# Two attention layers with layer norms, then a routed expert MLP

A Trainium2 kernel in raw Bass, and a series of changes to it. Each change is traced through the code, then its result is given.

Each engine runs its own block, and hand-written semaphores order the blocks. SP stages three bf16 parts of queries and keys through DRAM scratch into `QA` and `KA`. For each query block and group of four heads, TensorE writes `scores` to PSUM banks 0 to 3, ScalarE exponentiates them into `Pr`, and `values` accumulates into bank 4 (`acc`), which VectorE copies out in `evac` before the transpose and `norm`. GpSimd cuts the diagonal blocks, copies `V` into `vring` for the looped groups and for the step just before them, and shares the expert products with VectorE. The second layer's projections and the expert MLP run as side work in banks 6 and 7 between attention steps, and `general` computes an exact row maximum only where a flag says that the cheap softmax shift is not safe.

## The inputs

The reference program's inputs, by name, type and shape:

~~~text
L0_attn_x: float32 [1, 2048, 128]
L0_attn_q_proj_weight: float32 [128, 128]
L0_attn_k_proj_weight: float32 [128, 128]
L0_attn_v_proj_weight: float32 [128, 128]
L0_attn_o_proj_weight: float32 [128, 128]
L0_ffn_ln1_w: float32 [128]
L0_ffn_ln1_b: float32 [128]
L0_ffn_w_qkv: float32 [128, 384]
L0_ffn_w_proj: float32 [128, 128]
L0_ffn_ln2_w: float32 [128]
L0_ffn_ln2_b: float32 [128]
L0_ffn_gate_w: float32 [128, 8]
L0_ffn_gate_b: float32 [8]
L0_ffn_w1: float32 [8, 128, 512]
L0_ffn_w2: float32 [8, 512, 128]
~~~

## The kernel

This version passes the check below. Parts that the changes do not touch are left out, as marked.

~~~python
from contextlib import ExitStack
import numpy as np
import concourse.bass as bass
from concourse import mybir
ALU = mybir.AluOpType
ACT = mybir.ActivationFunctionType
AX = mybir.AxisListType
F32 = mybir.dt.float32
BF16 = mybir.dt.bfloat16
U32 = mybir.dt.uint32
I32 = mybir.dt.int32
S = 2048
D = 128
H = 16
DK = D // H
E = 8
HID = 4 * D
EPS = 1e-5
THETA = 10000.0
P = 128
NP = 3
ROWS = NP * NP * DK
SHIFT_ROW = 96
KR = SHIFT_ROW + 1
BLK = 512
NB = S // BLK
TB = BLK // P
G = 4
HG = H // G
SCALE = float(1.0 / np.sqrt(DK))
VW = DK + 1
NSUB = 64
RING = 4
UNDER = 64.0 / SCALE
SPAN = 124.0 / SCALE
WSLOTS = 3
PSLOTS = 4
SIDE_FIRST, SIDE_LAST = 18, 30
UNROLLED = 2
def steps_of(causal, qb):
    return TB * (qb + 1) if causal else S // P
def first_step(causal, qb):
    return sum(G * steps_of(causal, b) for b in range(qb))
def ring_steps(causal, qb):
    return sum(1 + (G - UNROLLED) * steps_of(causal, b) for b in range(qb))
def pre_step(c):
    n, steps = 2 * TB * E, SIDE_LAST + 1 - SIDE_FIRST
    return next(k for k in range(steps) if n * (k + 1) // steps >= (c + 1) * E) + SIDE_FIRST - S // P
def build(nc, xT_d, x_d, wa_d, wo_d, wqkv_d, wproj_d, ln1w_d, ln1b_d, ln2w_d, ln2b_d, gw_d, gb_d,
          w1_d, w2_d, cos_d, sin_d, ident_d, blk_d, cmask_d, iota_d, out_d):
    ctx = ExitStack()
    with ctx:
        def sb(name, shape, dt=F32):
            return ctx.enter_context(nc.sbuf_tensor(name, shape, dt))
        def sem(name):
            return ctx.enter_context(nc.semaphore(name))
        KA = sb("key_rows", [P, H * S], BF16)
        QA = sb("query_rows", [P, 2 * H * BLK], BF16)
        parts = sb("parts", [P, 4 * NP * BLK], BF16)
        q3 = parts[:, 0:2 * NP * BLK].rearrange("p (s j t) -> p s j t", s=2, j=NP)
        k3 = parts[:, 2 * NP * BLK:].rearrange("p (s j t) -> p s j t", s=2, j=NP)
        wring = parts[:, :].bitcast(F32).rearrange("p (s e n) -> p s e n", s=WSLOTS, e=E)
        V = sb("values", [P, (S // P) * H * VW])
        vring = sb("values_ring", [P, RING, HG, VW])
        Pr = sb("probs", [P, 2, HG, BLK])
        xn = sb("x_rows", [P, S // P, D])
# ... lines 67 to 127 left out
        k_scratch = nc.dram_tensor("k_scratch", (2, NP, DK, H, S), BF16, kind="Internal").ap()
        q_scratch = nc.dram_tensor("q_scratch", (2, NP, DK, H, S), BF16, kind="Internal").ap()
        ps = ctx.enter_context(nc.psum_tensor("ps", [P, 8, BLK], F32))
        acc, psT = ps[:, 4, :], ps[:, 5, :]
        psT4 = psT.rearrange("p (i d) -> p i d", i=TB)
        ps6, ps7 = ps[:, 6, :], ps[:, 7, :]
# ... lines 134 to 139 left out
        A = {}
        for a in (1, 2):
            s = {}
            for n in ("q_proj", "k_proj", "v_proj", "q_taken", "k_taken", "v_taken", "q_split", "k_split",
                      "sq_q", "sq_k", "nk_mm", "nk_max", "kdiag", "kmb_mm", "nq_mm", "nq_taken",
                      "shift", "shiftT", "negc", "ok", "ok_mm", "flag", "final",
                      "S", "exp", "pv", "v", "evac", "recip", "pt", "norm", "post_t", "post_e", "post_p",
                      "post_x"):
                s[n] = sem(f"a{a}_{n}")
            for n in ("gen_s", "gen_f", "gen_d"):
                s[n] = [sem(f"a{a}_{n}{b}") for b in range(NB)]
            for n in ("k_rows", "q_rows"):
                s[n] = [sem(f"a{a}_{n}{b}") for b in range(2)]
            s["c_row"] = sem(f"a{a}_c_row")
            A[a] = s
        dg_seen = sem("dg_seen")
        A[1]["dg"] = sem("a1_cut")
        k_early = sem("k_rows_early")
        z, zT, hTs, kbd, low_mm, low_taken, v_moved = (
            sem(n) for n in ("a2_z", "a2_zT", "a2_hT", "k_blockdiag_set", "low_mm", "low_taken", "v_moved"))
# ... lines 160 to 165 left out
        Vv = V[:, :].rearrange("p (k h w) -> p k h w", h=H, w=VW)
        kaf, qaf = KA[:, :].bitcast(F32), QA[:, :].bitcast(F32)
        block = ctx.enter_context(nc.Block())
        @block.sync
        def _(sp):
# ... lines 171 to 186 left out
            def to_scratch(p3, scratch, b):
                sp.dma_start(scratch[:, :, :, b * BLK:(b + 1) * BLK].rearrange("j d h t -> (d h) j t"), p3
                             ).then_inc(scratch_out, 16)
                parts_out[0] += 16
            def scratch_written():
                sp.wait_ge(scratch_out, parts_out[0])
            def key_rows(a, heads, t0, t1, done):
                src = k_scratch[a - 1].rearrange("j d h t -> (j d) h t")
                for i in range(NP):
                    for j in range(NP):
                        r = (i * NP + j) * DK
                        sp.dma_start(KAv[r:r + DK, heads, t0:t1], src[i * DK:(i + 1) * DK, heads, t0:t1]
                                     ).then_inc(done, 16)
            def query_rows(a, b):
                src = q_scratch[a - 1, :, :, :, b * BLK:(b + 1) * BLK].rearrange("j d h t -> (j d) h t")
                for i in range(NP):
                    r = i * NP * DK
                    sp.dma_start(QAv[r:r + NP * DK, b % 2, :, :], src).then_inc(A[a]["q_rows"][b % 2], 16)
            def shift_row(a, b):
                sp.wait_ge(A[a]["final"], b + 1)
                sp.dma_start(QAv[SHIFT_ROW:SHIFT_ROW + 1, b % 2, :, :], negf[:, :]).then_inc(A[a]["c_row"], 16)
            def slot_free(a, b):
                if b >= 2:
                    sp.wait_ge(A[a]["S"], 2 * first_step(a == 1, b - 1))
                elif a == 2:
                    sp.wait_ge(A[1]["S"], 2 * first_step(True, NB - 1 + b))
            sp.wait_ge(init, 3)
            for b in range(NB):
                sp.wait_ge(A[1]["q_split"], b + 1)
                to_scratch(q3[:, b % 2], q_scratch[0], b)
                sp.wait_ge(A[1]["k_split"], b + 1)
                to_scratch(k3[:, b % 2], k_scratch[0], b)
                scratch_written()
                key_rows(1, slice(0, H), b * BLK, (b + 1) * BLK, A[1]["k_rows"][b % 2])
                if b < 2:
                    query_rows(1, b)
            shift_row(1, 0)
            for qb in range(1, NB):
                if qb >= 2:
                    slot_free(1, qb)
                    query_rows(1, qb)
                shift_row(1, qb)
                sp.wait_ge(A[2]["q_split"], qb)
                to_scratch(q3[:, (qb - 1) % 2], q_scratch[1], qb - 1)
                sp.wait_ge(A[2]["k_split"], qb)
                to_scratch(k3[:, (qb - 1) % 2], k_scratch[1], qb - 1)
            scratch_written()
            slot_free(2, 0)
            query_rows(2, 0)
            last = NB - 1
            for g in range(G):
                sp.wait_ge(A[1]["S"], 2 * (first_step(True, last) + (g + 1) * steps_of(True, last)))
                key_rows(2, slice(g * HG, (g + 1) * HG), 0, last * BLK, k_early)
            sp.wait_ge(A[2]["q_split"], NB)
            to_scratch(q3[:, last % 2], q_scratch[1], last)
            sp.wait_ge(A[2]["k_split"], NB)
            to_scratch(k3[:, last % 2], k_scratch[1], last)
            scratch_written()
            key_rows(2, slice(0, H), last * BLK, S, A[2]["k_rows"][0])
            query_rows(2, 1)
            shift_row(2, 0)
            def expert_weights(n):
                b, c = n // (2 * TB), n % (2 * TB)
                if n >= WSLOTS:
                    sp.wait_ge(m_mm, (n - WSLOTS + 1) * E)
                u = slice(c % TB * P, (c % TB + 1) * P)
                src = w1_d[:, :, u] if c < TB else w2_d[:, u, :]
                sp.dma_start(wring[:, n % WSLOTS], src.rearrange("e p n -> p e n")).then_inc(ld_m[n % WSLOTS], 16)
            def rows_out(b):
                sp.wait_ge(m_out, b + 1)
                sp.dma_start(out_d[b * BLK:(b + 1) * BLK, :].rearrange("(i p) d -> p i d", p=P), zb[:, :, :]
                             ).then_inc(m_done, 16)
            sp.wait_ge(low_mm, S // P)
            for n in range(WSLOTS):
                expert_weights(n)
            for qb in range(1, NB + 1):
                if qb < NB:
                    if qb >= 2:
                        slot_free(2, qb)
                        query_rows(2, qb)
                    shift_row(2, qb)
                for n in range(2 * TB):
                    n += (qb - 1) * 2 * TB + WSLOTS
                    if n < NB * 2 * TB:
                        expert_weights(n)
                rows_out(qb - 1)
            sp.wait_ge(m_done, 16 * NB)
        @block.tensor
        def _(pe):
            def mm(out, l, r, start=True, stop=True):
                return nc.tensor.matmul(out, l, r, start=start, stop=stop, skip_group_check=True)
            def turned(out, rows, m=P):
                for i in range(TB):
                    last = nc.tensor.transpose(out[0:m, i * P:(i + 1) * P], rows(i), ident[:, :])
                return last
            def project1(b):
                s = A[1]
# ... lines 284 to 293 left out
            def project2(b):
                s = A[2]
                pe.wait_ge(hTs, b + 1)
                mm(ps6, wqkv[:, 0:D], hT[:, :]).then_inc(s["q_proj"], 1)
                mm(ps7, wqkv[:, D:2 * D], hT[:, :]).then_inc(s["k_proj"], 1)
            def project2_values(b):
                s = A[2]
                pe.wait_ge(s["q_taken"], b + 1)
                for i in range(TB):
                    last = mm(ps[:, 6, i * D:(i + 1) * D], hT[:, i * P:(i + 1) * P], wqkv[:, 2 * D:3 * D])
                last.then_inc(s["v_proj"], 1)
            def key_norms(a, b):
                s = A[a]
                if a == 1 and b == 0:
                    pe.wait_ge(init, 3)
                pe.wait_ge(s["sq_k"], b + 1)
# ... lines 310 to 312 left out
            def key_bound(a, n, t):
                s = A[a]
                pe.wait_ge(s["kdiag"], n)
                mm(ps[:, 7, 0:H], onesf[0:H, :], kdg[:, :]).then_inc(s["kmb_mm"], 1)
# ... lines 317 to 327 left out
                if t == 0:
                    pe.wait_ge(kbd, 1)
                pe.wait_ge(A[2]["nq_taken"], b + 1)
                pe.wait_ge(low_taken, t)
                for c in range(H * NSUB // BLK):
                    last = mm(ps[:, 6 + c, :], q3[:, b % 2, 0, i * P:(i + 1) * P], kblk[:, c * BLK:(c + 1) * BLK])
                last.then_inc(low_mm, 1)
            def shift_turn(a, b, n):
                s = A[a]
                pe.wait_ge(s["shift"], n)
                turned(ps7, lambda i: shf[:, b * TB + i, :], H).then_inc(s["shiftT"], 1)
            def count_ok(a, n):
                s = A[a]
                pe.wait_ge(s["ok"], n)
                mm(ps[0:1, 6, 0:1], oks[:, 1:2], onesf[:, 0:1]).then_inc(s["ok_mm"], 1)
            def general(a, qb, base):
                s = A[a]
                f = (a - 1) * NB + qb
                pe.wait_ge(s["flag"], qb + 1 if a == 1 else 1)
                bad = pe.value_load(flags[0:1, f:f + 1], min_val=0, max_val=P)
                with pe.If(bad != 0):
                    pe.wait_ge(s["q_rows"][qb % 2], 16 * NP * (qb // 2 + 1))
                    pe.wait_ge(s["exp"], 2 * base + 2)
                    with pe.Fori(0, H) as h:
                        for i in range(TB):
                            nk = qb * BLK + (i + 1) * P if a == 1 else S
                            pe.wait_ge(s["gen_f"][qb], h * TB + i + 1)
                            for c in range(0, nk, BLK):
                                n = min(BLK, nk - c)
                                last = mm(ps[:, c // BLK, 0:n],
                                          QA[0:ROWS, bass.ds(h * BLK + (qb % 2) * H * BLK + i * P, P)],
                                          KA[0:ROWS, bass.ds(h * S + c, n)])
                            last.then_inc(s["gen_s"][qb], 1)
                    pe.wait_ge(s["gen_f"][qb], H * TB + 1)
                    turned(ps7, lambda i: mnat[:, i, :], H).then_inc(s["gen_s"][qb], 1)
            def scores(s, slot, g, kt_at, t, lo):
                for p in range(2):
                    pe.wait_ge(s["exp"], 2 * t + p + 1)
                    for hh in range(2):
                        h = g * HG + 2 * p + hh
                        last = mm(ps[:, 2 * p + hh, lo:BLK], KA[0:KR, bass.ds(h * S + kt_at, P)],
                                  QA[0:KR, bass.ds(h * BLK + slot * H * BLK + lo, BLK - lo)])
                    last.then_inc(s["S"], 1)
            def values(a, step, n):
                s = A[a]
                t, i, lo = step["t"], step["i"], step["lo"]
                if step["ring"] is not None:
                    pe.wait_ge(s["v"], step["ring"])
                pe.wait_ge(s["exp"], 2 * t + 4)
                if step["cut"] is not None:
                    pe.wait_ge(s["dg"], step["cut"])
                if step["start"] and not (isinstance(n, int) and n == 0):
                    pe.wait_ge(s["evac"], n)
                for hh in range(HG):
                    w = vring[:, i, hh, :] if step["ring"] is not None else Vv[:, step["kt"], step["g"] * HG + hh, :]
                    last = mm(acc[32 * hh:32 * hh + VW, lo:BLK], w, Pr[:, i % 2, hh, lo:BLK],
                              start=step["start"], stop=step["stop"])
                last.then_inc(s["pv"], 1)
            def turn(a, n):
                s = A[a]
                pe.wait_ge(s["evac"], n + 1)
                turned(psT, lambda i: accs[:, i * P:(i + 1) * P]).then_inc(s["pt"], 1)
            def post_turn(a, qb):
                s = A[a]
                pe.wait_ge(s["norm"], G * (qb + 1))
                turned(ps6, lambda i: att[:, i, :]).then_inc(s["post_t"], 1)
            def post_project(a, qb):
                s = A[a]
                pe.wait_ge(s["post_e"], qb + 1)
                for i in range(TB):
                    last = mm(ps[:, 7, i * D:(i + 1) * D], attT[:, i * P:(i + 1) * P], (wo if a == 1 else wproj)[:, :])
                last.then_inc(s["post_p"], 1)
            def z_turn(b):
                pe.wait_ge(z, b + 1)
                turned(ps6, lambda i: zb[:, i, :]).then_inc(zT, 1)
            def m_turn(b):
                pe.wait_ge(m_z, b + 1)
                turned(ps6, lambda i: zb[:, i, :]).then_inc(m_zT, 1)
            def m_gate(b):
                pe.wait_ge(m_h, b + 1)
                for i in range(TB):
                    last = mm(ps[:, 7, i * E:(i + 1) * E], hT[:, i * P:(i + 1) * P], gw[:, :])
                last.then_inc(m_g, 1)
            def m_onehot(b):
                pe.wait_ge(m_oh, b + 1)
                turned(ps7, lambda i: oh[:, i, :], E).then_inc(m_ohT, 1)
            def m_masks(b, e0, e1):
                pe.wait_ge(m_ohTs, b + 1)
                for e in range(e0, e1):
                    pe.wait_ge(m_ms, b * E + max(0, e - 1))
                    mm(ps[:, 6 + e % 2, :], esel[:, e * P:(e + 1) * P], ohT[:, :]).then_inc(m_mk, 1)
# ... lines 419 to 437 left out
            def m_back(b):
                pe.wait_ge(m_yT, b + 1)
                turned(ps7, lambda i: yT[:, i * P:(i + 1) * P]).then_inc(m_yn, 1)
            def group(a, qb, g, n, pending, side):
                s = A[a]
                causal = a == 1
                T = steps_of(causal, qb)
                t0 = first_step(causal, qb) + g * T
                full = qb if causal else NB
                looped = not isinstance(g, int)
                ring0 = ring_steps(causal, qb) + 1 + (g - UNROLLED) * T if looped else None
                pos = [0]
                g_last = not looped and g == UNROLLED - 1
                def step(kb, i, diag, opening):
                    nonlocal pending
                    lo = i * P if diag else 0
                    at = kb * TB + i
                    scores(s, qb % 2, g, kb * BLK + i * P, t0 + at, lo)
                    if pending is not None:
                        values(a, pending, n)
                    pending = dict(t=t0 + at, i=i, lo=lo, g=g, kt=at, ring=ring0 + at + 1 if looped else None,
                                   cut=n * TB + i + 1 if diag else None, start=opening and i == 0, stop=False)
                    if opening and i == 2 and not (isinstance(n, int) and n == 0):
                        turn(a, n - 1)
                    for f in side.get(pos[0], ()):
                        f()
                    pos[0] += 1
                def steps(kb, diag, opening):
                    for i in range(TB):
                        step(kb, i, diag, opening)
                steps(0, full == 0, True)
                if full > 1:
# ... lines 470 to 475 left out
                    else:
                        for kb in range(1, full):
                            steps(kb, False, False)
                if causal and full > 0:
                    steps(full, True, False)
                return last_step(a, qb, g) if g_last else dict(pending, stop=True)
            def last_step(a, qb, g):
                causal = a == 1
                T = steps_of(causal, qb)
                return dict(t=first_step(causal, qb) + (g + 1) * T - 1, i=TB - 1, lo=(TB - 1) * P if causal else 0,
                            ring=ring_steps(causal, qb) + 1 + (g + 1 - UNROLLED) * T,
                            cut=(G * qb + g + 1) * TB if causal else None, start=False, stop=True)
            def attention(a, side):
                causal = a == 1
                s = A[a]
                general(a, 0, 0)
                pending = None
                for qb in range(NB):
                    base, T = first_step(causal, qb), steps_of(causal, qb)
                    if causal:
                        pe.wait_ge(s["k_rows"][qb % 2], 16 * NP * NP * (qb // 2 + 1))
                    elif qb == 0:
                        pe.wait_ge(k_early, 16 * NP * NP * G)
                        pe.wait_ge(s["k_rows"][0], 16 * NP * NP)
                        pe.wait_ge(v_moved, 1)
                    pe.wait_ge(s["q_rows"][qb % 2], 16 * NP * (qb // 2 + 1))
                    pe.wait_ge(s["c_row"], 16 * (qb + 1))
                    todo = side(qb)
                    for g in range(UNROLLED):
                        here = {p - g * T: f for p, f in todo.items() if g * T <= p < (g + 1) * T}
                        if g == 1 and qb + 1 < NB:
                            general(a, qb + 1, base + T)
                        pending = group(a, qb, g, G * qb + g, pending, here)
                    with pe.Fori(UNROLLED, G) as g:
                        group(a, qb, g, G * qb + g, last_step(a, qb, g - 1), {})
                    pending = last_step(a, qb, G - 1)
                values(a, pending, 0)
                turn(a, G * NB - 1)
            def side1(qb):
# ... lines 515 to 521 left out
            def side2(qb):
# ... lines 523 to 527 left out
                for e in range(0, E, 2):
                    todo[13 + e // 2] = [lambda e=e: m_masks(b, e, e + 2)]
                first, last, n = SIDE_FIRST, SIDE_LAST, 2 * TB * E
                cuts = [n * k // (last + 1 - first) for k in range(last + 2 - first)]
                for k in range(last + 1 - first):
# ... lines 533 to 571 left out
        def _(act):
            def exps(a, t, i, lo):
                s = A[a]
                act.wait_ge(s["pv"], t + 3)
                for p in range(2):
                    act.wait_ge(s["S"], 2 * t + p + 1)
                    nc.scalar.activation(Pr[:, i % 2, 2 * p:2 * p + 2, lo:BLK], ps[:, 2 * p:2 * p + 2, lo:BLK],
                                         ACT.Exp, scale=SCALE).then_inc(s["exp"], 1)
            def group(a, qb, g, side):
# ... lines 581 to 583 left out
                def steps(kb, diag):
                    for i in range(TB):
                        exps(a, t0 + kb * TB + i, i, i * P if diag else 0)
                        if isinstance(kb, int):
                            for f in side.get(kb * TB + i, ()):
                                f()
                if full and isinstance(g, int) and side:
                    for kb in range(full):
                        steps(kb, False)
                elif full:
                    with act.Fori(0, full) as kb:
                        steps(kb, False)
                if causal:
                    steps(full, True)
            def pre_copy(b, c):
                act.wait_ge(m_mm, b * 2 * TB * E + (c + 1) * E)
                if c == 0 and b:
                    pass
                nc.scalar.activation(hid[:, c, :], ps[:, 6 + c % 2, :], ACT.Copy).then_inc(m_xh, 1)
            def tanh(b, c):
                act.wait_ge(m_arg, b * TB + c + 1)
                nc.scalar.activation(tg[:, c % 2, :], tg[:, c % 2, :], ACT.Tanh,
                                     scale=float(np.sqrt(2.0 / np.pi))).then_inc(m_tanh, 1)
# ... lines 607 to 634 left out
            tanh(b, TB - 1)
        @block.gpsimd
        def _(pool):
            chain = [0]
            def link(ins):
                chain[0] += 1
                ins.then_inc(pch, 1)
                pool.wait_ge(pch, chain[0])
            def split_k(b):
                s = A[1]
                pool.wait_ge(s["k_taken"], b + 1)
                if b >= 2:
                    pool.wait_ge(s["k_rows"][b % 2], 16 * NP * NP * (b // 2))
                link(nc.gpsimd.tensor_tensor(ka[:, :], ka[:, :], kr[:, :], ALU.add))
                kk = k3[:, b % 2]
                link(nc.gpsimd.tensor_copy(kk[:, 0, :], ka[:, :]))
                if b:
                    pool.wait_ge(s["nk_mm"], b)
                nc.gpsimd.tensor_tensor(sq[:, 1, :], ka[:, :], ka[:, :], ALU.mult).then_inc(s["sq_k"], 1)
                pool.wait_ge(s["sq_k"], b + 1)
                link(nc.gpsimd.tensor_tensor(ka[:, :], ka[:, :], kk[:, 0, :], ALU.subtract))
                link(nc.gpsimd.tensor_copy(kk[:, 1, :], ka[:, :]))
                nc.gpsimd.tensor_tensor(kk[:, 2, :], ka[:, :], kk[:, 1, :], ALU.subtract).then_inc(s["k_split"], 1)
            def cut(t, i):
                s = A[1]
                pool.wait_ge(s["exp"], 2 * t + 4)
                pool.sem_inc(dg_seen, 1)
                at = Pr[:, i % 2, :, i * P:(i + 1) * P]
                nc.gpsimd.affine_select(out=at, in_=at, compare_op=ALU.is_ge, fill=0.0, base=0,
                                        pattern=[[0, HG], [1, P]], channel_multiplier=-1).then_inc(s["dg"], 1)
            def group(a, qb, g, ring):
                s = A[a]
                causal = a == 1
                full = qb if causal else NB
                t0 = first_step(causal, qb) + g * steps_of(causal, qb)
                def copy_in(kb, i):
                    t = t0 + kb * TB + i
                    pool.wait_ge(s["pv"], t + 1)
                    nc.gpsimd.tensor_copy(
                        vring[:, i, :, :],
                        V[:, bass.ds((kb * TB + i) * H * VW + g * HG * VW, HG * VW)].rearrange(
                            "p (h w) -> p h w", h=HG)).then_inc(s["v"], 1)
                def steps(kb, diag):
                    for i in range(TB):
                        if ring:
                            copy_in(kb, i)
                        if diag:
                            cut(t0 + kb * TB + i, i)
                if full and ring:
                    with pool.Fori(0, full) as kb:
                        steps(kb, False)
                if causal:
                    steps(full, True)
                if not ring and g == UNROLLED - 1:
                    copy_in(steps_of(causal, qb) // TB - 1, TB - 1)
            def products(b, k0, k1):
                for k in range(k0, k1):
                    n = b * 2 * TB * E + k
                    if n % 2 == 0:
                        continue
                    c, e = k // E, k % E
                    if k == 1:
                        pool.wait_ge(m_ms, (b + 1) * E)
                    if n >= PSLOTS:
                        pool.wait_ge(m_mm, n - PSLOTS + 1)
                    if c >= TB:
                        pool.wait_ge(m_hid, b * TB + c - TB + 1)
                    nc.gpsimd.tensor_tensor(prod[:, n % PSLOTS, :], hT[:, :] if c < TB else hid[:, c - TB, :],
                                            ms[:, e, :], ALU.mult).then_inc(m_pp, 1)
            link(nc.gpsimd.memset(qaf[64:P, :], 0.0))
            link(nc.gpsimd.memset(V[:, :], 1.0))
            nc.gpsimd.memset(oks[:, :], 0.0).then_inc(init, 1)
            for a in (1, 2):
                pool.sem_inc(A[a]["pv"], RING)
                pool.sem_inc(A[a]["exp"], 2)
            for b in range(NB):
                split_k(b)
            for b in range(NB):
                pool.wait_ge(A[1]["v_taken"], b + 1)
            for a in (1, 2):
                causal = a == 1
                if a == 2:
                    pool.wait_ge(A[1]["pv"], RING + first_step(True, NB))
                    pool.wait_ge(A[2]["v_taken"], NB)
                    nc.gpsimd.tensor_copy(Vv[:, :, :, 0:DK], v2).then_inc(v_moved, 1)
                    pool.wait_ge(v_moved, 1)
                for qb in range(NB):
                    if not causal and qb:
                        products(qb - 1, 0, 2 * TB * E)
                    for g in range(UNROLLED):
                        group(a, qb, g, False)
                    with pool.Fori(UNROLLED, G) as g:
                        group(a, qb, g, True)
            products(NB - 1, 0, 2 * TB * E)
        @block.vector
        def _(dve):
            chain = [0]
            def link(ins):
                chain[0] += 1
                ins.then_inc(dch, 1)
                dve.wait_ge(dch, chain[0])
            tt, ts, copy = nc.vector.tensor_tensor, nc.vector.tensor_scalar, nc.vector.tensor_copy
            def mark(ins, s, n):
                ins.then_inc(s, 1)
                dve.wait_ge(s, n)
            def rsqrt(y, v, h, t, turns):
                link(ts(y.bitcast(I32), v.bitcast(I32), -0.5, 1597463007.0, ALU.mult, ALU.add))
                link(ts(h, v, -0.5, None, ALU.mult))
                for _ in range(turns):
                    link(tt(t, y, y, ALU.mult))
                    link(tt(t, t, h, ALU.mult))
                    link(nc.vector.scalar_tensor_tensor(out=y, in0=t, scalar=1.5, in1=y, op0=ALU.add, op1=ALU.mult))
            def layernorm(dst, src):
                for i in range(TB):
                    ins = nc.vector.bn_stats(st[:, i, :], src[:, i, :])
                link(ins)
                for i in range(TB):
                    ins = nc.vector.bn_aggr(mv[:, i, :], st[:, i, :])
                link(ins)
                v, y, h, t = (nw[:, n, :] for n in range(4))
# ... lines 755 to 759 left out
            def cut_in_parts(work, p3, square):
                link(copy(p3[:, 0, :], work))
                link(tt(square, work, work, ALU.mult))
                link(tt(work, work, p3[:, 0, :], ALU.subtract))
                link(copy(p3[:, 1, :], work))
                return tt(p3[:, 2, :], work, p3[:, 1, :], ALU.subtract)
            def split1(b):
# ... lines 767 to 776 left out
                if b >= 2:
                    dve.wait_ge(s["k_rows"][b % 2], 16 * NP * NP * (b // 2))
                if b:
                    dve.wait_ge(s["nq_mm"], b)
# ... lines 781 to 784 left out
            def take_key_norms(a, b):
                s = A[a]
                dve.wait_ge(s["nk_mm"], b + 1)
                mark(nc.vector.tensor_reduce(kmx[:, (b > 0):(b > 0) + 1], ps[0:H, 7, :], AX.X, ALU.max),
                     s["nk_max"], b + 1)
                if b:
                    link(tt(kmx[:, 0:1], kmx[:, 0:1], kmx[:, 1:2], ALU.max))
            def spread_key_norms(a, n):
                s = A[a]
                ts(kdg[:, :], ident[0:H, 0:H], kmx[:, 0:1], 1.03, ALU.mult, ALU.mult).then_inc(s["kdiag"], 1)
                dve.wait_ge(s["kmb_mm"], n)
                link(copy(kmb[:, :], ps[:, 7, 0:H]))
# ... lines 797 to 804 left out
            def shift(a, b0, b1, n):
# ... lines 806 to 813 left out
                link(tt(u, u, w[0], ALU.mult))
                mark(nc.vector.scalar_tensor_tensor(out=c, in0=u, scalar=-UNDER, in1=lo, op0=ALU.add, op1=ALU.max),
                     s["shift"], n)
                link(tt(u, u, lo, ALU.subtract))
                link(nc.vector.scalar_tensor_tensor(out=u, in0=q2, scalar=1e-10, in1=u, op0=ALU.mult, op1=ALU.max))
                link(nc.vector.scalar_tensor_tensor(out=u, in0=km, scalar=1e-10, in1=u, op0=ALU.mult, op1=ALU.max))
                link(ts(u, u, SPAN, None, ALU.is_le))
                link(nc.vector.tensor_reduce(oks[:, 0:1], u, AX.XY, ALU.min))
                ts(oks[:, 1:2], oks[:, 0:1], -1.0, 1.0, ALU.mult, ALU.add).then_inc(s["ok"], 1)
            def take_shift(a, b, n):
                s = A[a]
                dve.wait_ge(s["shiftT"], n)
                mark(ts(negc[:, b * BLK:(b + 1) * BLK], ps[0:H, 7, :], -1.0, None, ALU.mult), s["negc"], n)
            def take_ok(a, b0, b1, n):
                s = A[a]
                f = (a - 1) * NB
                dve.wait_ge(s["ok_mm"], n)
                mark(copy(flags[0:1, f + b0:f + b1], ps[0:1, 6, 0:1].to_broadcast([1, b1 - b0])), s["flag"], n)
            def general(a, qb):
                s = A[a]
                f = (a - 1) * NB + qb
                if qb:
                    dve.wait_ge(s["c_row"], 16 * qb)
                elif a == 2:
                    dve.wait_ge(A[1]["c_row"], 16 * NB)
                bad = dve.value_load(flags[0:1, f:f + 1], min_val=0, max_val=P)
                with dve.If(bad != 0):
                    dve.sem_inc(s["gen_f"][qb], 1)
                    with dve.Fori(0, H) as h:
                        for i in range(TB):
                            dve.wait_ge(s["gen_s"][qb], h * TB + i + 1)
                            to = mnat[:, i, bass.ds(h, 1)]
                            if a == 1:
                                at, seen = i * P, (h * TB + i) * 2
                                tt(masked[:, :], ps[:, qb, at:at + P], cmask[:, :], ALU.add)
                                flat = ps[:, :, :].rearrange("p b t -> p (b t)")
                                n = qb * BLK + at
                                if n:
                                    ins = nc.vector.tensor_reduce(mpart[:, 0:1], flat[:, 0:n], AX.X, ALU.max)
                                else:
                                    ins = nc.vector.memset(mpart[:, 0:1], -3e38)
                                mark(ins, s["gen_d"][qb], seen + 1)
                                mark(nc.vector.tensor_reduce(mpart[:, 1:2], masked[:, :], AX.X, ALU.max),
                                     s["gen_d"][qb], seen + 2)
                                tt(to, mpart[:, 0:1], mpart[:, 1:2], ALU.max).then_inc(s["gen_f"][qb], 1)
                            else:
                                nc.vector.tensor_reduce(to, ps[:, 0:4, :], AX.XY, ALU.max).then_inc(s["gen_f"][qb], 1)
                    dve.wait_ge(s["gen_s"][qb], H * TB + 1)
                    mark(ts(negc[:, qb * BLK:(qb + 1) * BLK], ps[0:H, 7, :], -1.0, None, ALU.mult),
                         s["gen_d"][qb], 2 * H * TB + 1 if a == 1 else 1)
                copy(negf[:, :], negc[:, qb * BLK:(qb + 1) * BLK]).then_inc(s["final"], 1)
            def evac(a, done):
                s = A[a]
                dve.wait_ge(s["pv"], RING + done)
                copy(accs[:, :], acc).then_inc(s["evac"], 1)
            def norm(a, n, g):
                s = A[a]
                dve.wait_ge(s["pt"], n + 1)
                v = psT.rearrange("p (i h c) -> p i h c", i=TB, h=HG)
                mark(nc.vector.reciprocal(rec[:, :, :], v[:, :, :, DK]), s["recip"], n + 1)
                o = att[:, :, bass.ds(g * HG * DK, HG * DK)].rearrange("p i (h d) -> p i h d", h=HG)
                tt(o, v[:, :, :, 0:DK], rec[:, :, :].unsqueeze(3).to_broadcast([P, TB, HG, DK]), ALU.mult
                   ).then_inc(s["norm"], 1)
            def post(a, qb):
                s = A[a]
                dve.wait_ge(s["post_t"], qb + 1)
                copy(attT[:, :], ps6).then_inc(s["post_e"], 1)
                dve.wait_ge(s["post_p"], qb + 1)
                xb = xn[:, qb * TB:(qb + 1) * TB, :]
                if a == 1 and qb == 0:
                    dve.wait_ge(ld_x, 16)
                mark(tt(xb if a == 1 else yb[:, :, :], xb, ps7r, ALU.add), s["post_x"], qb + 1)
            def rows_to_h(b):
                xb = xn[:, b * TB:(b + 1) * TB, :]
                link(layernorm(xb, xb))
                layernorm(zb, xb).then_inc(z, 1)
            def split2(b):
# ... lines 891 to 920 left out
                for i in range(TB):
                    t = b * TB + i
                    dve.wait_ge(low_mm, t + 1)
                    mark(nc.vector.tensor_reduce(low[:, t, :], ps[:, 6:8, :].rearrange("p b (h t) -> p (b h) t", t=NSUB),
                                                 AX.X, ALU.max), low_taken, t + 1)
            def route(b):
# ... lines 927 to 936 left out
                for i in range(TB):
                    ins = nc.vector.max(mx8[:, i, :], lg[:, i, :])
                link(ins)
                for i in range(TB):
                    ins = nc.vector.max_index(ix8[:, i, :], mx8[:, i, :], lg[:, i, :])
                link(ins)
                link(copy(ixf[:, :], ix8[:, :, 0]))
# ... lines 944 to 948 left out
            def masks(b, e0, e1):
                for e in range(e0, e1):
                    dve.wait_ge(m_mk, b * E + e + 1)
                    mark(copy(ms[:, e, :], ps[:, 6 + e % 2, :]), m_ms, b * E + e + 1)
            def products(b, c):
                for k in range(c * E, (c + 1) * E, 2):
                    n = b * 2 * TB * E + k
                    if n >= PSLOTS:
                        dve.wait_ge(m_mm, n - PSLOTS + 1)
                    tt(prod[:, n % PSLOTS, :], hT[:, :] if c < TB else hid[:, c - TB, :], ms[:, k % E, :], ALU.mult
                       ).then_inc(m_pd, 1)
            def gelu_arg(b, c):
                dve.wait_ge(m_xh, b * TB + c + 1)
                x, t = hid[:, c, :], tg[:, c % 2, :]
                link(tt(t, x, x, ALU.mult))
                link(ts(t, t, 0.044715, 1.0, ALU.mult, ALU.add))
                tt(t, t, x, ALU.mult).then_inc(m_arg, 1)
            def gelu(b, c):
                dve.wait_ge(m_tanh, b * TB + c + 1)
                x, t = hid[:, c, :], tg[:, c % 2, :]
                mark(nc.vector.scalar_tensor_tensor(out=x, in0=t, scalar=1.0, in1=x, op0=ALU.add, op1=ALU.mult),
                     m_hid, b * TB + c + 1)
            def experts(b):
# ... lines 972 to 989 left out
            def finish(b):
                xb = xn[:, b * TB:(b + 1) * TB, :]
                dve.wait_ge(m_yn, b + 1)
                link(tt(xb, xb, ps7r, ALU.add))
                layernorm(zb, xb).then_inc(m_out, 1)
            def attention(a):
                causal = a == 1
                general(a, 0)
                for qb in range(NB):
                    base, T = first_step(causal, qb), steps_of(causal, qb)
                    if qb:
                        norm(a, G * qb - 1, G - 1)
                        post(a, qb - 1)
                        if not causal:
                            route(qb - 1)
                            masks(qb - 1, 0, 6)
                    if qb + 1 < NB:
                        general(a, qb + 1)
                    evac(a, base + T)
                    if qb and not causal:
                        masks(qb - 1, 6, E)
                    if qb and causal:
                        rows_to_h(qb - 1)
                    norm(a, G * qb, 0)
                    if qb and causal:
                        split2(qb - 1)
                    if qb and not causal:
                        experts(qb - 1)
                    evac(a, base + 2 * T)
                    if qb and not causal:
                        finish(qb - 1)
                    with dve.Fori(UNROLLED, G) as g:
                        norm(a, G * qb + g - 1, g - 1)
                        evac(a, base + (g + 1) * T)
                norm(a, G * NB - 1, G - 1)
                post(a, NB - 1)
            nc.vector.memset(kaf[64:96, :], 0.0)
            nc.vector.memset(kaf[96:97, :], float(np.uint32(0x3F803F80).view(np.float32))).then_inc(init, 1)
            nc.vector.memset(onesf[:, :], 1.0)
            dve.wait_ge(ld_w, 32)
            copy(blk[:, :], blkf[:, :]).then_inc(init, 1)
            dve.wait_ge(init, 3)
            for b in range(NB):
                split1(b)
                take_key_norms(1, b)
                spread_key_norms(1, b + 1)
                take_query_norms(1, b)
                shift(1, b, b + 1, b + 1)
                take_shift(1, b, b + 1)
                take_ok(1, b, b + 1, b + 1)
            dve.wait_ge(ld_e, 16 * 11)
            copy(esel[:, :].rearrange("k (e p) -> k e p", e=E), ident[0:E, 0:E].unsqueeze(2).to_broadcast([E, E, P]))
            attention(1)
# ... lines 1043 to 1056 left out
def kernel(**inputs):
    import concourse.bacc as _bacc
    from concourse.bass_utils import run_bass_kernel_spmd as _run
    def by_column(w, swapped=False):
        w = np.asarray(w).reshape(D, H, DK // 2, 2)
        return (w[:, :, :, ::-1] if swapped else w).reshape(D, H, DK).transpose(0, 2, 1).reshape(D, D)
# ... lines 1063 to 1073 left out
    given = dict(
# ... lines 1075 to 1078 left out
        gw=inputs["L0_ffn_gate_w"], gb=np.tile(np.asarray(inputs["L0_ffn_gate_b"]).reshape(1, E), (P, 1)),
# ... lines 1080 to 1083 left out
        iota=np.tile(np.arange(E, dtype=np.float32), (P, 1)),
# ... lines 1085 to 1087 left out
    for name, a in given.items():
        a = np.ascontiguousarray(a)
        arrays[f"in_{name}"] = a
        args.append(nc.dram_tensor(f"in_{name}", a.shape, mybir.dt.from_np(a.dtype), kind="ExternalInput").ap())
    out = nc.dram_tensor("out_0", (S, D), F32, kind="ExternalOutput").ap()
# ... lines 1093 to 1096 left out
~~~

## The check

Each version is built for the chip and then run in the instruction-level simulator with its race detector on. The run must end, and the outputs must be finite and agree with the reference within bounds. A version can fail by a data race (a PSUM bank conflict among them), a semaphore race, a deadlock, NaN or inf, wrong values, a read of memory that it has not written, or a refusal by the build. The simulator fills memory that was never written with NaN and refuses most reads of bytes that still belong to an earlier tile.

## Change 1, to the kernel above

~~~diff
--- before.py
+++ after.py
@@ -669,7 +669,7 @@
                 t0 = first_step(causal, qb) + g * steps_of(causal, qb)
                 def copy_in(kb, i):
                     t = t0 + kb * TB + i
-                    pool.wait_ge(s["pv"], t + 1)
+                    pool.wait_ge(s["pv"], 2 * t + 2)
                     nc.gpsimd.tensor_copy(
                         vring[:, i, :, :],
                         V[:, bass.ds((kb * TB + i) * H * VW + g * HG * VW, HG * VW)].rearrange(
@@ -705,7 +705,7 @@
             link(nc.gpsimd.memset(V[:, :], 1.0))
             nc.gpsimd.memset(oks[:, :], 0.0).then_inc(init, 1)
             for a in (1, 2):
-                pool.sem_inc(A[a]["pv"], RING)
+                pool.sem_inc(A[a]["pv"], 2 * RING)
                 pool.sem_inc(A[a]["exp"], 2)
             for b in range(NB):
                 split_k(b)
~~~

The change makes `copy_in` wait for `pv` to reach `2 * t + 2` instead of `t + 1`, and doubles the starting credit of `pv` to `2 * RING`. Two things are to be checked: whether the increments of `values` reach the new threshold before TensorE needs that copy, and whether the unchanged `pv` waits in `exps` and `evac` still stand for the same finished steps.

`values` adds one to `pv` per step, on a credit of 8. GpSimd's first copy, `copy_in(0, 3)` in group 1 of block 0, has t = 7 and now waits for 16, which means steps 0 to 7 finished. Step 7's own `values` has `ring` = 1 and waits for `v` at 1, which only this copy raises, so `pv` would stop at 15. That circle closes later than the next fault, because `values` of step 4 already waits for `evac` at 1.

`exps` at t = 2 wants `pv` at 5, and the credit alone meets it. Its wait on `S` still covers `Pr`, since `scores` of step 2 stand behind `values` of step 0 on TensorE.

`evac(1, 4)` waits for `RING + done` = 8. On a credit of 4 that count stood for the four steps of group 0. The credit now gives 8 with no step finished. VectorE's `copy(accs[:, :], acc)` therefore reads bank 4 with nothing ordering it against another engine's use of that bank, the matmuls of `values` among them. That is a data race on `acc`.

Verdict: it fails with a data race.

Result: the version failed with a data race.

~~~text
PsumBankConflict: PSUM bank conflict (core 0): DVE READ(ps) and the earlier Activation READ(ps) both use PSUM bank 4, partitions 0-31, and nothing orders them: the earlier instruction is Activation instruction #4 and engine DVE is only synchronized with Activation instructions through #3. Two engines may not access one 2048-byte PSUM bank within the same 32-partition quadrant at the same time, reads included and whether or not their bytes overlap (here partitions 0-127 on Activation and 0-127 on DVE): the bank is one single-ported RAM per partition and the hardware does not arbitrate. On trn2 the NEFF runs to completion and NRT reports TRAINIUM_NC_ERROR_TYPE_PSUM_COLLISION (NRT_EXEC_COMPLETED_WITH_ERR, code 1004), a colliding read can return corrupted data and a colliding Activation or DVE write is mostly dropped; measured for every pairing of a PE write, an Activation read or write and a DVE read or write in one block, clean across quadrants and across banks. Order the two with a semaphore wait, or put them on different banks. (neuron-cc's scheduler fences such pairs, in a pass concourse does not run; Tile serializes the accesses to each PSUM bank.)
[cut]
~~~

## Change 2, to the kernel above

~~~diff
--- before.py
+++ after.py
@@ -222,10 +222,10 @@
                     query_rows(1, b)
             shift_row(1, 0)
             for qb in range(1, NB):
-                if qb >= 2:
-                    slot_free(1, qb)
-                    query_rows(1, qb)
                 shift_row(1, qb)
+                if qb + 1 < NB:
+                    slot_free(1, qb + 1)
+                    query_rows(1, qb + 1)
                 sp.wait_ge(A[2]["q_split"], qb)
                 to_scratch(q3[:, (qb - 1) % 2], q_scratch[1], qb - 1)
                 sp.wait_ge(A[2]["k_split"], qb)
@@ -261,10 +261,10 @@
                 expert_weights(n)
             for qb in range(1, NB + 1):
                 if qb < NB:
-                    if qb >= 2:
-                        slot_free(2, qb)
-                        query_rows(2, qb)
                     shift_row(2, qb)
+                if qb + 1 < NB:
+                    slot_free(2, qb + 1)
+                    query_rows(2, qb + 1)
                 for n in range(2 * TB):
                     n += (qb - 1) * 2 * TB + WSLOTS
                     if n < NB * 2 * TB:
@@ -340,12 +340,19 @@
                 s = A[a]
                 pe.wait_ge(s["ok"], n)
                 mm(ps[0:1, 6, 0:1], oks[:, 1:2], onesf[:, 0:1]).then_inc(s["ok_mm"], 1)
+            def keys_there(a, qb):
+                if a == 1:
+                    pe.wait_ge(A[1]["k_rows"][qb % 2], 16 * NP * NP * (qb // 2 + 1))
+                elif qb == 0:
+                    pe.wait_ge(k_early, 16 * NP * NP * G)
+                    pe.wait_ge(A[2]["k_rows"][0], 16 * NP * NP)
             def general(a, qb, base):
                 s = A[a]
                 f = (a - 1) * NB + qb
                 pe.wait_ge(s["flag"], qb + 1 if a == 1 else 1)
                 bad = pe.value_load(flags[0:1, f:f + 1], min_val=0, max_val=P)
                 with pe.If(bad != 0):
+                    keys_there(a, qb)
                     pe.wait_ge(s["q_rows"][qb % 2], 16 * NP * (qb // 2 + 1))
                     pe.wait_ge(s["exp"], 2 * base + 2)
                     with pe.Fori(0, H) as h:
@@ -360,6 +367,7 @@
                             last.then_inc(s["gen_s"][qb], 1)
                     pe.wait_ge(s["gen_f"][qb], H * TB + 1)
                     turned(ps7, lambda i: mnat[:, i, :], H).then_inc(s["gen_s"][qb], 1)
+                    pe.wait_ge(s["gen_d"][qb], 2 * H * TB + 1 if a == 1 else 1)
             def scores(s, slot, g, kt_at, t, lo):
                 for p in range(2):
                     pe.wait_ge(s["exp"], 2 * t + p + 1)
~~~

The change issues `query_rows` for block `qb + 1` right after `shift_row` of block `qb` in both attentions, and adds `keys_there` and `gen_d` waits inside TensorE's `general`. Two things are to be checked: whether each moved `slot_free` wait covers the last read of its `QA` slot and can be met where SP now stands, and whether the added waits in `general` reach their counts.

`slot_free(a, b)` waits for `S` at `2 * first_step(a == 1, b - 1)`, which is two counts for every step through block b - 2, the slot's last reader. `general` of that block issues earlier on TensorE, and the Trainium skill ("TensorE: Matmul & The Clock Gate") says matmuls complete in program order. The first attention waits for 32 and 96. From SP, blocks 0 and 1 need the start-up loads and key, query and shift rows, all of them already issued. The second waits for 128 and 256. Block 1's expert work uses weights 0 to 7, and pass 1 issues up to 10 before the second wait. `shift_row(a, qb)` still follows `slot_free(a, qb)`, one pass earlier.

`key_rows` issues 9 DMAs of 16, so each block adds 144 to its `k_rows`, all issued before `shift_row(1, 0)`. The second attention gets 4 × 144 = 576 on `k_early` and 144 on `k_rows[0]`, both issued before `shift_row(2, 0)`. On `gen_d` VectorE adds 2 for each of 64 tiles plus 1, or 129; in the second attention it adds 1. Its last mark needs `gen_s` at 65, which TensorE raises just before waiting. Every wait is met.

Verdict: it passes the check.

Result: the version passed the check.

## Change 3, to the kernel above

~~~diff
--- before.py
+++ after.py
@@ -220,7 +220,8 @@
                 key_rows(1, slice(0, H), b * BLK, (b + 1) * BLK, A[1]["k_rows"][b % 2])
                 if b < 2:
                     query_rows(1, b)
-            shift_row(1, 0)
+                if b == 0:
+                    shift_row(1, 0)
             for qb in range(1, NB):
                 if qb >= 2:
                     slot_free(1, qb)
~~~

The change moves `shift_row(1, 0)` from after SP's first loop into that loop's first pass, behind `query_rows(1, 0)`. Two things are to be checked: whether row `SHIFT_ROW` of `QA` slot 0 is written after its memset and before TensorE passes `c_row`, and whether VectorE can raise `final` to 1 with only the DMAs that SP has issued by then.

SP passes `sp.wait_ge(init, 3)` before the loop. GpSimd adds its count to `init` on the memset of `oks`, which stands behind `link(nc.gpsimd.memset(qaf[64:P, :], 0.0))`, so row 96 of slot 0 is cleared before any DMA to it is issued. TensorE waits for `c_row` at 16 in `attention` before the groups of block 0. The row itself is ordered on both sides.

`shift_row(1, 0)` waits for `final` at 1. VectorE raises `final` at the end of `general(1, 0)`, inside `attention(1)`, behind its loop over `split1(b)` for b = 0 to 3. From b = 2 on, `split1` waits for `k_rows[b % 2]` at 144 × (b // 2). For b = 2 that is `k_rows[0]` at 144, and the nine DMAs of SP's pass 0 supply it.

For b = 3 it is `k_rows[1]` at 144. Those nine DMAs belong to SP's pass 1, behind the wait on `final`. SP waits for VectorE, VectorE waits in `split1(3)` for SP, and `k_rows[1]` stays at 0. GpSimd's `split_k(3)` waits on the same count. The circle is closed.

Verdict: it deadlocks.

Result: the version deadlocked.

~~~text
DeadlockException: Deadlock detected!
simulate(): machine quiescent with 8 timeline(s) still parked — deadlock:
  Core 0: SP waits for DVE, DVE waits for SP.
  The program has branches, so an instruction said to be still to come may never run.
  Core 0: SP is stuck at I-98 (DMACopy, kernel.py:207): a1_final (Sem137) is 0 and must be >= 1. DVE I-12073 (TensorCopy, kernel.py:865) would add 1, but comes 81 instructions after I-11898, where DVE is stuck; 3 more instructions would add to it.
  Core 0: DVE is stuck at I-11898 (EventSemaphore, just before kernel.py:782): a1_k_rows1 (Sem163) is 0 and must be >= 144. SP I-104 (DMACopy, kernel.py:198) would add 16, but comes 3 instructions after I-98, where SP is stuck; 17 more instructions would add to it.
[cut]
~~~
